# A change to a kernel

A Trainium2 kernel in raw Bass. Each change is traced through the code before it is run; then its result is given, and at the end why.

## The inputs

From the reference program:

~~~python
kernel_name = 'mk_xattn_seq_d4_seqx_r8_4c3444'
~~~

The reference program's inputs, by name, type and shape:

~~~text
x: float32 [8, 128, 256]
ctx_2048: float32 [8, 128, 256]
mask_BxS2_ik0: int32 [8, 128]
mask_BxS2_bf1: bool [8, 128]
mask_Bx1x2048_bf1: bool [8, 1, 256]
L0_xattn_Wqkv0: float32 [3072, 128]
L0_xattn_Wqkv1: float32 [3072, 128]
L0_xattn_Winj0: float32 [3072, 128]
L0_xattn_Winj1: float32 [3072, 128]
L0_xattn_Wo: float32 [128, 1024]
L0_xattn_bo: float32 [128]
L0_xattn_r_w_bias: float32 [16, 64]
L1_xattn_q_w: float32 [256, 256]
L1_xattn_q_b: float32 [256]
L1_xattn_kv_w: float32 [256, 512]
L1_xattn_kv_b: float32 [512]
L1_xattn_out_w: float32 [256, 256]
L1_xattn_out_b: float32 [256]
L1_xattn_postnorm_w: float32 [256]
L1_xattn_mlp_w1: float32 [256, 1024]
L1_xattn_mlp_b1: float32 [1024]
L1_xattn_mlp_w2: float32 [1024, 256]
L1_xattn_mlp_b2: float32 [256]
L2_xattn_ln1_w: float32 [256]
L2_xattn_ln1_b: float32 [256]
L2_xattn_q_w: float32 [256, 256]
L2_xattn_q_b: float32 [256]
L2_xattn_k_w: float32 [256, 256]
L2_xattn_k_b: float32 [256]
L2_xattn_v_w: float32 [256, 256]
L2_xattn_v_b: float32 [256]
L2_xattn_cproj_w: float32 [256, 256]
L2_xattn_cproj_b: float32 [256]
L2_xattn_ln2_w: float32 [256]
L2_xattn_ln2_b: float32 [256]
L2_xattn_fc_w: float32 [256, 1024]
L2_xattn_fc_b: float32 [1024]
L2_xattn_proj_w: float32 [1024, 256]
L2_xattn_proj_b: float32 [256]
L3_xattn_Wq: float32 [128, 128]
L3_xattn_bq: float32 [128]
L3_xattn_Wk: float32 [128, 128]
L3_xattn_bk: float32 [128]
L3_xattn_Wv: float32 [128, 128]
L3_xattn_bv: float32 [128]
~~~

## The kernel

This version passes the check below. Parts that the changes do not touch are left out, as marked.

~~~python
from contextlib import ExitStack
import concourse.bass as bass
from concourse import mybir
from concourse.alu_op_type import AluOpType as ALU
F32 = mybir.dt.float32
BF16 = mybir.dt.bfloat16
I32 = mybir.dt.int32
U8 = mybir.dt.uint8
ACT = mybir.ActivationFunctionType
AX_X = mybir.AxisListType.X
P = 128
B = 8
D = 256
NH = 16
HG = 4
NG = NH // HG
# ... lines 17 to 28 left out
NROWS = sum(n for _, n in ROWS.values())
STEPS = {0: 4, 1: 2, 2: 1, 3: 4}
# ... lines 31 to 48 stand in the diff
        "q3", "qp3"]
LAST = [u for u in BODY if u not in PROJ]
# ... lines 51 to 57 left out
def build(nc, z_in, ctxT_in, ctx_in, mask1, mask2, mask3, w0, wo, w1qk, w1v, w1o, w1a, w1b,
          w2qkv, w2o, w2a, w2b, w3, cols_in, rows_in, ident_in, hmask_in, sel_in, out):
    with ExitStack() as stack:
        def sb(name, shape, dt=F32):
            return stack.enter_context(nc.sbuf_tensor(name, shape, dt))
        def ps(name):
# ... lines 64 to 70 stand in the diff
        W0 = sb("W0", [P, 6, 4, 512])
        WO = sb("WO", [P, 8, P])
        W1QK = sb("W1QK", [P, 2, 2, D])
        W1V = sb("W1V", [P, 2, D])
        W1O = sb("W1O", [P, NG, D])
        W2QKV = sb("W2QKV", [P, 3, 2, D])
        W2O = sb("W2O", [P, NG, D])
        WA = sb("WA", [P, 2, 1024])
        WB = sb("WB", [P, 8, D])
        W3 = sb("W3", [P, 3, P])
        cols = sb("cols", [P, NCOLS])
# ... lines 82 to 90 stand in the diff
        A0 = work[:, 0:8 * D].rearrange("p (c l) -> p c l", l=D)
        Q12 = work[:, 0:NH * P].rearrange("p (h l) -> p h l", l=P)
        Q3 = work[:].rearrange("p (h l) -> p h l", l=D)
        X, T, G = (work[:, 1024 * i:1024 * i + 1024] for i in range(3))
# ... lines 95 to 100 left out
        K0 = sb("K0", [P, 8, D])
        K0b = sb("K0b", [P, 2, 2, D], BF16)
# ... lines 103 to 109 stand in the diff
        nmT0 = sb("nmT0", [P, 2, D], BF16)
        U3 = sb("U3", [P, NG, D])
        x0, lat, junk, rec = (U3[:, i, :] for i in range(4))
# ... lines 113 to 123 left out
        junk3 = Ax[:, 0:2, :].rearrange("p g k -> p (g k)")
# ... lines 125 to 131 left out
        stat = sb("stat", [P, 16])
        gate = sb("gate", [P, 3])
        half = sb("half", [P, 1])
# ... lines 135 to 144 left out
        m3 = sb("m3", [P, D])
        xm = sb("xm", [P, D])
        xn = xm
        stat3 = sb("stat3", [P, 4])
        C3 = sb("C3", [P, 4, D])
        scratch = nc.dram_tensor("scratch", [P, NG, D], F32, kind="Internal").ap()
# ... lines 151 to 156 left out
        ld_w0 = [sem(f"ld_w0_{i}") for i in range(6)]
        (ld_proj, ld_cols, ld_par, ld_rows, ld_wo, ld_w1, ld_w2, ld_w3, ld_mlp, ld_ctx, ld_res, ld_msk, ld_c3,
         st_u3, st_out) = (sem(n) for n in (
             "ld_proj", "ld_cols", "ld_par", "ld_rows", "ld_wo", "ld_w1", "ld_w2", "ld_w3", "ld_mlp", "ld_ctx",
             "ld_res", "ld_msk", "ld_c3", "st_u3", "st_out"))
        const_p, const_v = sem("const_p"), sem("const_v")
        mx_full = [sem(f"mx_full{i}") for i in range(2)]
        gp_full = [sem(f"gp_full{i}") for i in range(2)]
# ... lines 165 to 170 stand in the diff
             "Q0", "Qb", "K0", "V0", "A0", "x0", "x0T", "var0", "pow0", "latT", "lat", "hT", "qs",
             "Qx", "K1", "K1b", "V1", "K2",
             "K2b", "V2", "K3", "K3b", "v3", "V3", "Ax", "U3"))
        (s_res1, s_res2, s_xa, s_ssq, s_var, s_pow, s_xb, s_oT, s_X, s_sq, s_T, s_th, s_G, s_x1, s_x3) = (
            sem("s_" + n) for n in ("res1", "res2", "xa", "ssq", "var", "pow", "xb", "oT", "X", "sq", "T", "th",
                                    "G", "x1", "x3"))
        (s_msk, s_xm, s_nst, s_ninv, s_xn, s_v, s_std, s_o3) = (
            sem("s_" + n) for n in ("msk", "xm", "nst", "ninv", "xn", "v", "std", "o3"))
        v_step, p_step, f_step, v_apart, p_apart, n_apart = (
            sem(n) for n in ("v_step", "p_step", "f_step", "v_apart", "p_apart", "n_apart"))
        def is_first(b):
            return isinstance(b, int) and b == 0
# ... lines 183 to 201 left out
        by_tile = {"x0": s_x0,  "qs": s_qs, "K1": s_K1, "V1": s_V1,
                   "xa": s_xa, "oT": s_oT, "X": s_X, "K2": s_K2, "x1": s_x1, "V2": s_V2, "K3": s_K3,
                   "v3": s_v3, "x3": s_x3, "Q0": s_Q0, "K0": s_K0, "V0": s_V0}
# ... lines 205 to 207 left out
        def mx_bank_taken(b, n):
            L, g, u = MX_UNITS[n - 2]
# ... lines 210 to 222 stand in the diff
        def wait(eng, s, value):
            if isinstance(value, int) and value <= 0:
                return
            eng.wait_ge(s, value)
        class Apart:
            def __init__(self, eng, scratch, s, per_batch):
                self.eng, self.scratch, self.s, self.per_batch = eng, scratch, s, per_batch
            def begin(self, b):
                self.b, self.n = b, 0
            def wait(self, *waits):
                for s, v in waits:
                    wait(self.eng, s, v)
                wait(self.eng, self.s, self.b * self.per_batch + self.n)
                self.eng.tensor_tensor(self.scratch, half[:], half[:], ALU.add).then_inc(self.s, 1)
                self.n += 1
            def end(self):
                assert self.n == self.per_batch, self.n
        class Chain:
            def __init__(self, eng, s, per_batch):
                self.eng, self.s, self.per_batch = eng, s, per_batch
            def begin(self, b):
                self.b, self.n = b, 0
            def step(self, instruction, apart=None):
                instruction.then_inc(self.s, 1)
                self.n += 1
                if apart is not None:
                    apart.wait((self.s, self.b * self.per_batch + self.n))
                else:
                    self.eng.wait_ge(self.s, self.b * self.per_batch + self.n)
            def end(self):
                assert self.n == self.per_batch, self.n
# ... lines 254 to 294 left out
        def _(sp):
# ... lines 296 to 319 left out
            def body(b):
# ... lines 321 to 346 left out
                for half in range(2):
# ... lines 348 to 351 left out
                    for q in range(3):
                        for g in (2 * half, 2 * half + 1):
                            src = scratch.rearrange("(s r) g i -> g s r i", r=32)[g][:, 8 * q:8 * q + 8, :]
# ... lines 355 to 359 left out
        def _(pe):
            def project(name, o, k):
                bank, n = o.at(name)
# ... lines 363 to 367 left out
                if name[0] in "qk":
                    for c in range(2):
                        piece, at = divmod((2 * i + c + (8 if name[0] == "k" else 0)) * P, 512)
                        pe.wait_ge(ld_w0[piece], 16)
                        for s in range(2):
                            dst = GP[bank][:, c * D + s * P:c * D + s * P + P]
# ... lines 374 to 384 left out
            def maxima_pass(b, L, Kb, mrow, ready):
# ... lines 386 to 394 left out
                def maxima_pair(g, u):
# ... lines 396 to 398 left out
                    for s in range(2):
                        for i in range(2):
                            half = slice(64 * i, 64 * i + 64)
# ... lines 402 to 406 left out
                def maxima(g, u):
                    n = MX_UNITS.index((L, g, u))
                    dst = MX[n % 2]
# ... lines 410 to 412 left out
                    if mrow is not None:
                        keys = mrow.shape[1]
                        pe.matmul(dst[:].rearrange("p (a k) -> p a k", k=keys), sel[:, 0, :],
                                  mrow.unsqueeze(1).to_broadcast([P, 512 // keys, keys]), start=True, stop=False,
                                  skip_group_check=True)
# ... lines 418 to 449 left out
            def attention0(b, o, make, between):
                def scores(k):
# ... lines 452 to 455 left out
                    for r in range(2):
                        half = slice(64 * r, 64 * r + 64)
                        wait(pe, p_ready, SC_N * b + n - 1 + r)
                        pe.matmul(SC[r][:].rearrange("p (a l) -> p a l", l=D), sel[half, i, :],
                                  nmT0[half, g % 2, :].unsqueeze(1).to_broadcast([64, 2, D]),
                                  start=True, stop=False, skip_group_check=True)
                    for kc in range(2):
                        for r in range(2):
                            half = slice(64 * r, 64 * r + 64)
                            mm = pe.matmul(SC[r][:, kc * D:kc * D + D], K0[half, k, kc * P:kc * P + P],
                                           Q0[half, k, :], start=False, stop=True, skip_group_check=True)
# ... lines 467 to 495 stand in the diff
                        mm.then_inc(gp_full[bank], 1)
                for k in range(8):
                    for unit in order_of_maxima(0)[k]:
                        make(*unit)
# ... lines 500 to 518 stand in the diff
                    n = SC_BASE[L] + g * steps + u
                    heads, kc, w = unit_heads(L, g, u)
                    wait(pe, p_ready, SC_N * b + n - 1)
                    if u == 0:
                        pe.wait_ge(nmT_ready, shifts(b, L, g))
                    for j, h in enumerate(heads):
                        dst = SC[n % 2][:, j * w:j * w + w]
# ... lines 526 to 530 left out
                def pv(g, u):
                    n = SC_BASE[L] + g * steps + u
                    heads, kc, w = unit_heads(L, g, u)
                    m = PV_BASE[L] + (g // 2 if L == 3 else g)
                    pe.wait_ge(p_ready, SC_N * b + n + 1)
                    if u == 0 and (L < 3 or g % 2 == 0):
                        wait(pe, *pv_bank_taken(b, m))
                    at = w * (g % 2) if L == 3 else 0
                    for j, h in enumerate(heads):
                        s = 32 * (h % HG)
                        dst, v = PV[m % 2][s:s + 32, at:at + w], V(h, kc)
# ... lines 542 to 563 left out
            def body(b):
# ... lines 565 to 569 left out
                def begin(name, *ready):
                    bank, n = o.at(name)
                    pe.wait_ge(*o.bank_taken(name))
                    for s, v in ready:
                        pe.wait_ge(s, v)
                    return GP[bank], gp_full[bank]
# ... lines 576 to 587 left out
                def slots_out(name, W, which):
                    g, full = begin(name)
                    for s in range(NG):
                        pe.wait_ge(s_Ax, 8 * b + 4 * which + s + 1)
# ... lines 592 to 601 left out
                def mlp_out(name, which):
                    g, full = begin(name)
                    for f in range(8):
                        if f % 4 == 0:
                            pe.wait_ge(s_G, 4 * b + 2 * which + f // 4 + 1)
# ... lines 607 to 613 stand in the diff
                mm.then_inc(s_x0T, 1)
                fill("kp1", "kp2")
                heads_T("q1", W1QK[:, 0], lambda c: hT[:, c, P:D], P, (s_hT, b + 1), (ld_w1, 48))
                heads_T("k1", W1QK[:, 1], lambda c: hT[:, c, :], D, (ld_ctx, 32 * b + 32))
                def v1(name, kc):
                    g, full = begin(name)
                    for c in range(2):
                        mm = pe.matmul(g[:, 0:D], hT[:, c, kc * P:kc * P + P], W1V[:, c, :],
                                       start=(c == 0), stop=(c == 1))
# ... lines 623 to 629 stand in the diff
                    v1("v1c", 0)
# ... lines 631 to 633 left out
                attention(b, o, 1, make, lambda h: K1[:, h // 8, :], lambda h, n: Q12[:, h:h + n, :],
                          lambda h, kc: V1[:, kc, h, :], (s_V1, 2 * b + 2), amid=amid1)
# ... lines 636 to 677 left out
                attention(b, o, 3, make, lambda h: K3[:], lambda h, n: Q3[:, h % 12:h % 12 + n, :],
                          lambda h, kc: V3[:, kc, h, :],
                          (s_V3, b + 1), beside=beside, amid=lambda: fill("qp3"))
# ... lines 681 to 687 stand in the diff
            every_batch(body)
        @block.scalar
        def _(act):
            def take(o, name):
                bank, n = o.at(name)
                act.wait_ge(gp_full[bank], n + 1)
                return GP[bank]
            def project(name, o):
# ... lines 696 to 700 left out
                else:
                    s, w = divmod(i, 2)
                    act.activation(V0[:, s, w * 512:w * 512 + 512], g[:], ACT.Copy).then_inc(s_V0, 1)
            def shift_rows(b, L, g):
                n = MX_UNITS.index((L, g, "T"))
                w = D if L in (0, 3) else P
                act.wait_ge(mx_full[n % 2], b * (MX_N // 2) + n // 2 + 1)
# ... lines 708 to 714 left out
            def cast(b, L, g):
                j = 4 * L + g - 2
                k, j = (b - 1, j + 16) if j < 0 else (b, j)
                wait(act, mx_done, SC_N * k + SC_BASE[j // 4] + (j % 4 + 1) * STEPS[j // 4])
                dst = Qb[:, g % 2]
                if L == 0:
# ... lines 721 to 723 left out
                    dst, src = Qb[:, g % 2, 0:2, :], Q0[:, 2 * g:2 * g + 2, :]
                elif L == 3:
                    act.wait_ge(s_Qx, 11 * b + 8 + g)
                    src = Q3[:, HG * (g % 3):HG * (g % 3) + HG, :]
                else:
                    act.wait_ge(s_Qx, 11 * b + 4 * (L - 1) + g + 1)
                    dst, src = Qb[:, g % 2, :, 0:P], Q12[:, HG * g:HG * g + HG, :]
# ... lines 731 to 737 stand in the diff
                            shift_rows(b, 0, g)
                    if k == 0:
                        cast(b, 0, 2)
                    for n in (2 * k, 2 * k + 1):
# ... lines 742 to 751 stand in the diff
                    kc = unit_heads(L, *divmod(n, steps))[1]
# ... lines 753 to 760 stand in the diff
                if L in (1, 2):
# ... lines 762 to 800 left out
            def body(b):
# ... lines 802 to 848 left out
                def squares():
                    act.wait_ge(s_v3, b + 1)
                    act.activation(V3[:, :, :, 8:16], V3[:, :, :, 0:8], ACT.Square).then_inc(s_V3, 1)
                mlp(b, 1, lambda: None, lambda: (squares(), keys_bf16(K3[:], K3b[:], s_K3, s_K3b)))
                fill("vp3")
                def sums(i):
                    act.wait_ge(pv_done, SC_N * b + SC_BASE[3] + 8 * i + 8)
                    wait(act, st_u3, 32 * b)
                    act.activation(U3[:, 2 * i:2 * i + 2, :].rearrange("p g i -> p (g i)"), PV[(PV_BASE[3] + i) % 2][:],
                                   ACT.Copy).then_inc(s_U3, 1)
                act.wait_ge(s_qs, 3 * b + 3)
                for h in range(HG):
                    act.activation(Q3[:, h, :], qs[:], ACT.Copy, scale=hmask[:, 8 + h:9 + h])
                def after(n):
                    if n == 10:
                        sums(0)
                    if n in (8, 12, 14) and not is_last(b):
# ... lines 866 to 888 stand in the diff
                dve.wait_ge(gp_full[bank], n + 1)
                return GP[bank]
# ... lines 891 to 896 left out
            def maxima(b, L, g, u):
# ... lines 898 to 901 left out
                if L == 0:
                    for v in (u, u + 1):
                        n = MX_UNITS.index((0, g, v))
                        dve.wait_ge(mx_full[n % 2], b * (MX_N // 2) + n // 2 + 1)
# ... lines 906 to 911 left out
                dve.wait_ge(mx_full[n % 2], b * (MX_N // 2) + n // 2 + 1)
                if halves == 2:
                    dst, a = nm[:, g % 2, :, u], 2
                elif L == 2:
                    dst, a = nm[:, g // 2, g % 2, :], HG
                else:
                    a = HG // steps
                    dst = nm[:, g % 2, 0, a * u:a * u + a]
                dve.tensor_reduce(dst, MX[n % 2][:].rearrange("p (a k) -> p a k", a=a), AX_X, ALU.max,
                                  negate=True).then_inc(mx_done, 1)
            def attention0(b):
# ... lines 923 to 934 stand in the diff
                        amid()
# ... lines 936 to 938 left out
                for n in range(NG * STEPS[L]):
                    for unit in order_of_maxima(L)[n]:
# ... lines 941 to 956 stand in the diff
                dve.tensor_tensor(Ax[:, g, :], bank, den, ALU.mult).then_inc(s_Ax, 1)
            def queries(b, o, L, bias):
                g = take(o, f"q{L}")
                n = bias[2] - bias[1]
                dst, src = (t[:, 0:D].rearrange("p (c k) -> p c k", c=n) for t in (qs, g))
                dve.tensor_tensor(dst, src, colrange(*bias).unsqueeze(2).to_broadcast([P, n, D // n]), ALU.add)\
# ... lines 963 to 976 left out
            def mlp(b, o, names, bias, which):
                for i, name in enumerate(names):
                    g = take(o, name)
                    h = slice(512 * i, 512 * i + 512)
                    dve.tensor_tensor(X[:, h].rearrange("p (f k) -> p f k", k=P),
                                      g[:].rearrange("p (f k) -> p f k", k=P),
                                      colrange(bias, 4 * i, 4 * i + 4).unsqueeze(2).to_broadcast([P, 4, P]),
                                      ALU.add).then_inc(s_X, 1)
                for i in range(2):
                    h = slice(512 * i, 512 * i + 512)
                    dve.wait_ge(s_sq, 4 * b + 2 * which + i + 1)
                    dve.scalar_tensor_tensor(out=T[:, h], in0=T[:, h], scalar=1.0, in1=X[:, h], op0=ALU.add,
                                             op1=ALU.mult).then_inc(s_T, 1)
                for i in range(2):
                    h = slice(512 * i, 512 * i + 512)
                    dve.wait_ge(s_th, 4 * b + 2 * which + i + 1)
                    dve.scalar_tensor_tensor(out=G[:, h], in0=T[:, h], scalar=1.0, in1=X[:, h], op0=ALU.add,
                                             op1=ALU.mult).then_inc(s_G, 1)
            def layer_norm(b, src, ready, k, meanwhile=lambda: None):
                dve.wait_ge(*ready)
                chain.step(dve.bn_stats(stat[:, 8:14], src[:]), apart)
                chain.step(dve.bn_aggr(stat[:, 14:16], stat[:, 8:14]))
                dve.tensor_scalar(stat[:, 1:2], stat[:, 15:16], 1e-5, None, ALU.add).then_inc(s_var, 1)
                meanwhile()
                dve.wait_ge(s_pow, 3 * b + k)
# ... lines 1002 to 1022 stand in the diff
                apart.begin(b)
# ... lines 1024 to 1027 left out
                def v1(name, kc):
                    g = take(o, name)
# ... lines 1030 to 1037 stand in the diff
                                         op1=ALU.add).then_inc(s_x0, 1)
                dve.wait_ge(s_x0T, b + 1)
                g = PV[0]
# ... lines 1041 to 1046 left out
                dve.tensor_scalar(stat0[:, 16:18], stat0[:, 13:16:2], 1e-5, None, ALU.add).then_inc(s_var0, 1)
# ... lines 1048 to 1051 left out
                ins.then_inc(s_hT, 1)
# ... lines 1053 to 1061 left out
                dve.tensor_tensor(xa[:], g[:, 0:D], res1[:], ALU.add).then_inc(s_xa, 1)
                dve.wait_ge(s_ssq, b + 1)
                dve.tensor_scalar(stat[:, 1:2], stat[:, 0:1], 1.0 / D, 1e-6, ALU.mult, ALU.add).then_inc(s_var, 1)
                dve.wait_ge(s_pow, 3 * b + 1)
                dve.wait_ge(s_xa, 2 * b + 1)
# ... lines 1067 to 1074 stand in the diff
                                         op1=ALU.add).then_inc(s_x1, 1)
                def meanwhile():
                    g = take(o, "v2")
                    dve.tensor_tensor(V2[:, :, 0:16], g[:, 0:D].rearrange("p (h d) -> p h d", d=16),
                                      row("vb2").rearrange("p (h d) -> p h d", d=16), ALU.add).then_inc(s_V2, 1)
# ... lines 1080 to 1086 left out
                dve.tensor_tensor(xa[:], g[:, 0:D], res1[:], ALU.add).then_inc(s_xa, 1)
                layer_norm(b, xa, (s_xa, 2 * b + 2), 3)
                g = take(o, "v3")
                dve.tensor_tensor(V3[:, :, :, 0:8], g[:, 0:D].rearrange("p (c h d) -> p c h d", c=2, d=8),
                                  row("bv").rearrange("p (h d) -> p h d", d=8).unsqueeze(1)
                                  .to_broadcast([P, 2, NH, 8]), ALU.add).then_inc(s_v3, 1)
# ... lines 1093 to 1095 left out
                dve.scalar_tensor_tensor(out=x3[:], in0=g[:, 0:D], scalar=0.5, in1=res2[:], op0=ALU.mult,
                                         op1=ALU.add).then_inc(s_x3, 1)
                queries(b, o, 3, ("bq", 0, 1))
                dve.wait_ge(mx_done, SC_N * b + SC_BASE[2] + 3 * STEPS[2])
                for h in (0, 2):
                    block3(b, Qb[:, 0, h:h + 2], h).then_inc(s_Qb, 1)
                def steps3(n):
# ... lines 1103 to 1108 left out
                    if n == 3:
                        dve.wait_ge(sc_full, SC_N * b + SC_BASE[3] + 4)
                        block3(b, Q3[:, 0:HG, :], 3 * HG).then_inc(s_Qx, 1)
                    if not is_last(b):
# ... lines 1113 to 1120 stand in the diff
            dve.memset(nmT[:], 0.0)
            dve.memset(V1[:], 1.0)
# ... lines 1123 to 1130 left out
            for unit in early_maxima(None):
                maxima(0, 0, *unit)
# ... lines 1133 to 1144 stand in the diff
            def norm3(b):
                norm.begin(b)
                norm_apart.begin(b)
                pool.wait_ge(s_ninv, b + 1)
                norm.step(pool.tensor_tensor(stat3[:, 0:1], stat[:, 4:5], stat[:, 7:8], ALU.mult))
# ... lines 1150 to 1152 left out
                norm.step(pool.tensor_scalar(stat3[:, 1:2], stat3[:, 1:2], 0.0, 1e-5, ALU.max, ALU.add))
                norm.step(pool.tensor_tensor(stat3[:, 1:2], stat3[:, 1:2], half[:], ALU.pow), norm_apart)
                norm.step(pool.tensor_scalar(xn[:], xm[:], stat3[:, 0:1], stat3[:, 1:2], ALU.subtract, ALU.mult))
                pool.tensor_tensor(xn[:], xn[:], m3[:], ALU.mult).then_inc(s_xn, 1)
                norm.end()
# ... lines 1158 to 1171 stand in the diff
                        (b3row[0:1, :], m3row[0:1, :], NEG), (bcol[:, 0:1], m1col[:], NEG / 16),
                        (bcol[:, 2:3], m2col[:], NEG / 4), (bcol[:, 3:5], m3col[:], NEG * 8.0 ** -0.5)):
                    pool.tensor_scalar(dst, src, 0.0, value, ALU.is_equal, ALU.mult).then_inc(s_msk, 1)
                pool.wait_ge(s_var0, b + 1)
                pool.tensor_tensor(stat0[:, 18:20], stat0[:, 16:18], half[:].to_broadcast([P, 2]), ALU.pow)\
                    .then_inc(s_pow0, 1)
                pool.wait_ge(s_lat, b + 1)
                pool.tensor_tensor(res1[:], lat, row("ob1"), ALU.add).then_inc(s_res1, 1)
                pool.tensor_tensor(res2[:], lat, row("b2"), ALU.add).then_inc(s_res2, 1)
# ... lines 1181 to 1186 stand in the diff
                apart.wait((s_o3, b))
                pool.tensor_scalar(m3[:], m3row[:], 0.0, None, ALU.add).then_inc(s_msk, 1)
                power(b, 3)
                pool.tensor_tensor(res2[:], xa[:], row("pb"), ALU.add).then_inc(s_res2, 1)
                pool.wait_ge(s_x3, b + 1)
                pool.wait_ge(s_msk, N_MSK * (b + 1))
                pool.tensor_tensor(xm[:], x3[:], m3[:], ALU.mult).then_inc(s_xm, 1)
                apart.end()
            pool.memset(b1row[:], 0.0)
            pool.memset(b2row[:], 0.0)
# ... lines 1197 to 1211 stand in the diff
    return ident, hmask.astype(np.float32), sel
def kernel(**inputs):
    import numpy as np
# ... lines 1215 to 1237 left out
    ident, hmask, sel = launch_constants(np)
# ... lines 1239 to 1263 left out
~~~

## The check

Each version is built for the chip and then run in the instruction-level simulator with its race detector on. The run must end, and the outputs must be finite and agree with the reference within bounds. A version can fail by a data race, a semaphore race, a deadlock, NaN or inf, wrong values, a read of memory that it has not written, or a refusal by the build. The simulator fills memory that was never written with NaN and refuses most reads of bytes that still belong to an earlier tile.

## Change 1, to the kernel above

~~~diff
--- before.py
+++ after.py
@@ -31,18 +31,22 @@
 SC_BASE = {0: 0, 1: 16, 2: 24, 3: 28}
 SC_N = 44
 LAG = {1: 1, 2: 1, 3: 1}
-PV_BASE = {0: 0, 1: 10, 2: 14, 3: 18}
-PV_N = 20
-MX_UNITS = [(L, g, u) for L in (0, 1) for g in range(NG) for u in [*range(STEPS[L]), "T"]]
+PV_BASE = {0: 0, 1: 8, 2: 12, 3: 16}
+PV_N = 18
+PV0_AT = {0: 0, 1: 1, 2: 3, 3: 4}
+DEN_AT = {0: 2, 1: 5}
+MX_UNITS = [(0, g, u) for g in range(NG) for u in [*range(STEPS[0]), "T"]]
+MX_UNITS += [(0, m, u) for m in range(4) for u in ("B0", "B1")]
+MX_UNITS += [(1, g, u) for g in range(NG) for u in [*range(STEPS[1]), "T"]]
 MX_UNITS += [(2, 0, 0), (2, 1, 0), (2, 0, "T"), (2, 2, 0), (2, 3, 0), (2, 2, "T")]
 MX_UNITS += [(3, g, u) for g in range(NG) for u in [*range(STEPS[3]), "T"]]
 MX_N = len(MX_UNITS)
 SHIFTS = [(L, g) for L, g, u in MX_UNITS if u == "T"]
 SHIFT_N = len(SHIFTS)
 N_MSK = 7
-V_STEPS = 8 + 2 + 8 * 2 + 4
+V_STEPS = 2 + 8 * 2 + 4
 P_STEPS = 7
-F_STEPS = 7
+F_STEPS = 6
 PROJ = [f"qp{i}" for i in range(4)] + [f"kp{i}" for i in range(4)] + [f"vp{i}" for i in range(4)]
 BODY = ["wo", "kp0", "kp1", "kp2", "q1", "k1", "v1", "v1c", "qp0", "o1", "vp0", "oT", "vp1", "m0", "m1", "k2",
         "qp1", "w2", "kp3", "v2", "yT", "vp2", "q2", "qp2", "o2", "k3", "yT2", "v3", "n0", "n1", "vp3", "w4",
@@ -64,7 +68,8 @@
             return stack.enter_context(nc.psum_tensor(name, [P, 512], F32))
         def sem(name):
             return stack.enter_context(nc.semaphore(name))
-        MX = [ps(f"MX{i}") for i in range(2)]
+        MXP = stack.enter_context(nc.psum_tensor("MX", [P, 2, 512], F32))
+        MX = [MXP[:, i, :] for i in range(2)]
         SC = [ps(f"SC{i}") for i in range(2)]
         PV = [ps(f"PV{i}") for i in range(2)]
         GP = [ps(f"GP{i}") for i in range(2)]
@@ -82,9 +87,10 @@
         rows = sb("rows", [P, NROWS])
         ident = sb("ident", [P, P])
         identb = sb("identb", [P, P], BF16)
-        hmask = sb("hmask", [P, 8 + 16])
+        hmask = sb("hmask", [P, 8 + 16 + 128])
+        spread = hmask[:, 24:152].rearrange("p (i c) -> p i c", i=2)
         sel = sb("sel", [P, 2 * HG, P], BF16)
-        ones = sb("ones", [P, 64])
+        sums2 = sb("sums2", [P, 2, 32])
         stat0 = sb("stat0", [P, 20])
         work = sb("work", [P, 3 * HG * D])
         sel32 = work[:, 0:2 * HG * P].rearrange("p (h k) -> p h k", k=P)
@@ -103,7 +109,7 @@
         Qb = sb("Qb", [P, 2, HG, D], BF16)
         V0 = sb("V0", [P, 2, 1024])
         Pr = sb("Pr", [P, 4, 512])
-        Psum = sb("Psum", [P, 2, 512])
+        Psum = sb("Psum", [P, 4, 512])
         nm = sb("nm", [P, 2, 2, HG], BF16)
         nmT = sb("nmT", [P, 2, D], BF16)
         nm0 = sb("nm0", [P, 2, 2, P], BF16)
@@ -165,6 +171,7 @@
         sc_full, pv_done, den_done = sem("sc_full"), sem("pv_done"), sem("den_done")
         mx_done, nmT_ready, p_ready, ps_ready = (
             sem(n) for n in ("mx_done", "nmT_ready", "p_ready", "ps_ready"))
+        s_U0, s_R0, s_c3 = sem("s_U0"), sem("s_R0"), sem("s_c3")
         (s_Q0, s_Qb, s_K0, s_V0, s_A0, s_x0, s_x0T, s_var0, s_pow0, s_latT, s_lat, s_hT, s_qs,
          s_Qx, s_K1, s_K1b, s_V1, s_K2,
          s_K2b, s_V2, s_K3, s_K3b, s_v3, s_V3, s_Ax, s_U3) = (sem("s_" + n) for n in (
@@ -210,13 +217,19 @@
             k = b - 1 if n < 2 else b
             if u == "T":
                 return nmT_ready, SHIFT_N * k + SHIFTS.index((L, g)) + 1
+            if u in ("B0", "B1"):
+                return s_A0, 4 * k + g + 1
             return mx_done, SC_N * k + SC_BASE[L] + g * STEPS[L] + u + 1
         def pv_bank_taken(b, m):
             k, m = (b - 1, m + PV_N - 2) if m < 2 else (b, m - 2)
-            if m < 8:
-                return s_A0, 8 * k + m + 1
+            for i in range(4):
+                if m == PV0_AT[i]:
+                    return s_U0, 4 * k + i + 1
+            for i in range(2):
+                if m == DEN_AT[i]:
+                    return s_R0, 2 * k + i + 1
             if m < PV_BASE[1]:
-                return (s_hT, k + 1) if m == 8 else (s_lat, k + 1)
+                return (s_hT, k + 1) if m == 6 else (s_lat, k + 1)
             if m < PV_BASE[3]:
                 return s_Ax, 8 * k + m - PV_BASE[1] + 1
             return s_U3, 2 * k + m - PV_BASE[3] + 1
@@ -467,29 +480,53 @@
                             if kc == 1:
                                 mm.then_inc(sc_full, 1)
                 def pv(k):
+                    m, i = divmod(k, 2)
+                    bank = PV[PV0_AT[m] % 2]
                     pe.wait_ge(p_ready, SC_N * b + 2 * k + 2)
-                    wait(pe, *pv_bank_taken(b, k))
+                    if i == 0:
+                        wait(pe, *pv_bank_taken(b, PV0_AT[m]))
                     for kc in range(2):
                         for j in range(2):
                             h = 2 * k + j
-                            mm = pe.matmul(PV[k % 2][64 * j:64 * j + 64, 0:D], V0[:, kc, h * 64:h * 64 + 64],
+                            mm = pe.matmul(bank[64 * j:64 * j + 64, i * D:i * D + D], V0[:, kc, h * 64:h * 64 + 64],
                                            Pr[:, h % 4, kc * D:kc * D + D], start=(kc == 0), stop=(kc == 1),
                                            skip_group_check=True)
                             if kc == 1:
                                 mm.then_inc(pv_done, 1)
-                def denominator(c):
-                    pe.wait_ge(ps_ready, 8 * b + c + 1)
-                    for j in range(2):
-                        mm = pe.matmul(PV[c % 2][64 * j:64 * j + 64, D:2 * D], ones[:],
-                                       Psum[:, c % 2, j * D:j * D + D], start=True, stop=True,
-                                       skip_group_check=True)
+                def denominators(m):
+                    half, i = divmod(m, 2)
+                    bank = PV[DEN_AT[half] % 2]
+                    if i == 0:
+                        wait(pe, *pv_bank_taken(b, DEN_AT[half]))
+                    pe.wait_ge(ps_ready, 7 * b + min(2 * m + 2, 7))
+                    for j in range(4):
+                        dst = bank[32 * j:32 * j + 32, 0:D]
+                        if m == 3 and j >= 2:
+                            for kc in range(2):
+                                mm = pe.matmul(dst, sums2[:, i, :], Pr[:, j, kc * D:kc * D + D],
+                                               start=(i == 0), stop=True, skip_group_check=True)
+                        else:
+                            mm = pe.matmul(dst, sums2[:, i, :],
+                                           Psum[:, (2 * m + j // 2) % 4, j % 2 * D:j % 2 * D + D],
+                                           start=(i == 0), stop=True, skip_group_check=True)
                     mm.then_inc(den_done, 1)
+                def spread_out(m):
+                    n = MX_UNITS.index((0, m, "B0"))
+                    for i in range(2):
+                        wait(pe, *mx_bank_taken(b, n + i))
+                    pe.wait_ge(s_R0, 2 * b + m // 2 + 1)
+                    for j in range(4):
+                        mm = pe.matmul(MX[j // 2][64 * (j % 2):64 * (j % 2) + 64, 0:D],
+                                       spread[32 * j:32 * j + 32, m % 2, :], rec[32 * j:32 * j + 32, :],
+                                       start=True, stop=True, skip_group_check=True)
+                        if j % 2:
+                            mm.then_inc(mx_full[j // 2], 1)
                 def out_chunk(c):
                     bank, n = o.at("wo")
                     if c == 0:
                         pe.wait_ge(*o.bank_taken("wo"))
                         pe.wait_ge(ld_wo, 16)
-                    pe.wait_ge(s_A0, 8 * b + c + 1)
+                    pe.wait_ge(s_A0, 4 * b + c // 2 + 1)
                     mm = pe.matmul(GP[bank][:, 0:D], WO[:, c, :], A0[:, c, :], start=(c == 0), stop=(c == 7),
                                    skip_group_check=True)
                     if c == 7:
@@ -500,19 +537,23 @@
                     scores(k)
                     if k == 1:
                         pe.wait_ge(s_V0, 4 * b + 4)
+                    if k in (3, 7):
+                        denominators(k // 2 - 1)
                     if k >= 1:
                         pv(k - 1)
-                    if k >= 2:
-                        denominator(k - 2)
-                    if k >= 3:
-                        out_chunk(k - 3)
+                    if k == 4:
+                        denominators(1)
+                    if k >= 6:
+                        spread_out(k - 6)
                 pv(7)
-                denominator(6)
-                out_chunk(5)
-                denominator(7)
-                out_chunk(6)
+                denominators(3)
+                for c in range(4):
+                    out_chunk(c)
                 between()
-                out_chunk(7)
+                for m in (2, 3):
+                    spread_out(m)
+                for c in range(4, 8):
+                    out_chunk(c)
             def attention(b, o, L, make, K, Qf, V, v_ready, beside=None, amid=None):
                 steps = STEPS[L]
                 def scores(g, u):
@@ -607,7 +648,7 @@
                         mm = pe.matmul(g[:, 0:D], G[:, f * P:f * P + P], WB[:, f, :], start=(f == 0), stop=(f == 7))
                     mm.then_inc(full, 1)
                 attention0(b, o, maxima0(b), lambda: fill("kp0"))
-                wait(pe, *pv_bank_taken(b, 8))
+                wait(pe, *pv_bank_taken(b, 6))
                 pe.wait_ge(s_x0, b + 1)
                 for c in range(2):
                     mm = pe.transpose(PV[0][:, c * P:c * P + P], x0[:, c * P:c * P + P], ident[:])
@@ -623,7 +664,7 @@
                     mm.then_inc(full, 1)
                 v1("v1", 1)
                 def amid1():
-                    wait(pe, *pv_bank_taken(b, 9))
+                    wait(pe, *pv_bank_taken(b, 7))
                     for c in range(2):
                         mm = pe.transpose(PV[1][:, c * P:c * P + P], hT[:, c, P:D], ident[:])
                     mm.then_inc(s_latT, 1)
@@ -681,7 +722,7 @@
             for name in PROJ:
                 project(name, prologue, 0)
             pe.wait_ge(const_v, 2)
-            pe.wait_ge(const_p, 1)
+            pe.wait_ge(const_p, 3)
             pe.wait_ge(ld_par, 48)
             for unit in early_maxima(None):
                 maxima0(0)(*unit)
@@ -731,7 +772,16 @@
                 act.activation(dst, src, ACT.Copy).then_inc(s_Qb, 1)
             def early(b):
                 return [lambda: cast(b, 0, 0), lambda: cast(b, 0, 1), lambda: shift_rows(b, 0, 0)]
+            def moments3(b):
+                act.wait_ge(s_xm, b + 1)
+                for i, (src, func) in enumerate(((xm, ACT.Copy), (xm, ACT.Square), (m3, ACT.Copy))):
+                    act.activation(junk3, src[:], func, accum_out=stat[:, 4 + i:5 + i]).then_inc(s_nst, 1)
+                    act.wait_ge(s_nst, 3 * b + i + 1)
             def attention0(b):
+                def evacuate(m):
+                    act.wait_ge(pv_done, SC_N * b + 4 * m + 4)
+                    act.activation(A0[:, 2 * m:2 * m + 2, :].rearrange("p c l -> p (c l)"), PV[PV0_AT[m] % 2][:],
+                                   ACT.Copy).then_inc(s_U0, 1)
                 for k in range(8):
                     for g, u in order_of_maxima(0)[k]:
                         if u == "T":
@@ -742,10 +792,15 @@
                         act.wait_ge(sc_full, SC_N * b + n + 1)
                         wait(act, pv_done, SC_N * b + n - 3)
                         if n >= 4:
-                            act.wait_ge(ps_ready, 8 * b + (n - 4) // 2 + 1)
+                            act.wait_ge(ps_ready, 7 * b + (n - 4) // 2 + 1)
                         act.activation(Pr[:, n % 4, :], SC[n % 2][:], ACT.Exp, scale=0.125).then_inc(p_ready, 1)
+                    if k == 0 and not is_first(b):
+                        moments3(b - 1)
                     if k == 1:
                         cast(b, 0, 3)
+                    if k in (2, 4, 6):
+                        evacuate(k // 2 - 1)
+                evacuate(3)
             def attention(b, L, scale, after=None, amid=None, filling=None):
                 steps = STEPS[L]
                 def exp(n):
@@ -753,8 +808,8 @@
                     n += SC_BASE[L]
                     act.wait_ge(sc_full, SC_N * b + n + 1)
                     wait(act, pv_done, SC_N * b + n - 3)
-                    if 4 <= n < 20:
-                        act.wait_ge(ps_ready, 8 * b + (n - 4) // 2 + 1)
+                    if n in (16, 17):
+                        act.wait_ge(ps_ready, 7 * b + 7)
                     bias = {1: bcol[:, kc:kc + 1], 2: bcol[:, 2:3], 3: bcol[:, 3 + kc:4 + kc]}[L]
                     act.activation(Pr[:, n % 4, :], SC[n % 2][:], ACT.Exp, bias=bias, scale=scale)\
                         .then_inc(p_ready, 1)
@@ -866,23 +921,19 @@
                         early(b + 1)[(8, 12, 14).index(n)]()
                 attention(b, 3, 8.0 ** -0.5, after)
                 sums(1)
-                act.wait_ge(s_xm, b + 1)
-                for i, (src, func) in enumerate(((xm, ACT.Copy), (xm, ACT.Square), (m3, ACT.Copy))):
-                    act.activation(junk3, src[:], func, accum_out=stat[:, 4 + i:5 + i]).then_inc(s_nst, 1)
-                    act.wait_ge(s_nst, 3 * b + i + 1)
             for name in PROJ[4:]:
                 project(name, prologue)
             act.wait_ge(const_v, 2)
-            act.wait_ge(const_p, 1)
+            act.wait_ge(const_p, 3)
             act.wait_ge(ld_cols, 16)
             for step in early(0):
                 step()
             every_batch(body)
+            moments3(B - 1)
             std3(B - 1)
         @block.vector
         def _(dve):
             chain = Chain(dve, v_step, V_STEPS)
-            ending = Chain(dve, f_step, F_STEPS)
             apart = Apart(dve, gate[:, 1:2], v_apart, 11)
             def take(o, name):
                 bank, n = o.at(name)
@@ -923,12 +974,16 @@
                 for k in range(8):
                     for unit in order_of_maxima(0)[k]:
                         maxima(b, 0, *unit)
-                    if k == 2:
+                    if k == 3 and not is_first(b):
+                        end3(b - 1)
+                    if k == 5:
                         wait(dve, st_u3, 32 * b)
-                    if k >= 2:
-                        quotient0(b, k - 2)
-                    if k == 5 and not is_first(b):
-                        end3(b - 1)
+                        reciprocals0(b, 0)
+                    if k >= 6:
+                        quotient0(b, k - 6)
+                reciprocals0(b, 1)
+                quotient0(b, 2)
+                quotient0(b, 3)
             def attention(b, L, after_step=None, amid=lambda: None):
                 for g, u in order_of_maxima(L)[-1]:
                     if (g, u) == (0, "T"):
@@ -941,16 +996,23 @@
                         maxima(b, L, *unit)
                     if after_step:
                         after_step(n)
-            def quotient0(b, c):
-                dve.wait_ge(den_done, 8 * b + c + 1)
-                wait(dve, s_Ax, 8 * b) if c == 0 else dve.wait_ge(s_A0, 8 * b + c)
-                chain.step(dve.reciprocal(rec, PV[c % 2][:, D:2 * D]))
-                dve.tensor_tensor(A0[:, c, :], PV[c % 2][:, 0:D], rec, ALU.mult).then_inc(s_A0, 1)
+            def reciprocals0(b, half):
+                dve.wait_ge(den_done, 4 * b + 2 * half + 2)
+                if half:
+                    dve.wait_ge(s_A0, 4 * b + 2)
+                dve.reciprocal(rec, PV[DEN_AT[half] % 2][:, 0:D]).then_inc(s_R0, 1)
+            def quotient0(b, m):
+                n = MX_UNITS.index((0, m, "B0"))
+                for i in range(2):
+                    dve.wait_ge(mx_full[i], b * (MX_N // 2) + n // 2 + 1)
+                dve.wait_ge(s_U0, 4 * b + m + 1)
+                dve.tensor_tensor(A0[:, 2 * m:2 * m + 2, :], MXP[:, :, 0:D], A0[:, 2 * m:2 * m + 2, :], ALU.mult)\
+                    .then_inc(s_A0, 1)
             def quotient(b, L, g):
                 bank = PV[(PV_BASE[L] + g) % 2][:, 0:P]
                 used = NG * (L - 1) + g
                 den = rec[:, g % 2 * P:g % 2 * P + P]
-                apart.wait((s_Ax, 8 * b + used - 1) if used > 1 else (s_A0, 8 * b + 8),
+                apart.wait((s_Ax, 8 * b + used - 1) if used > 1 else (s_A0, 4 * b + 4),
                            (pv_done, SC_N * b + SC_BASE[L] + (g + 1) * STEPS[L]))
                 chain.step(dve.stream_shuffle(den, bank, [16 + r % 16 for r in range(32)]))
                 chain.step(dve.reciprocal(den, den))
@@ -1002,21 +1064,10 @@
                 dve.tensor_scalar(xb[:], src[:], stat[:, 14:15], stat[:, 2:3], ALU.subtract, ALU.mult)\
                     .then_inc(s_xb, 1)
             def end3(b):
-                ending.begin(b)
+                dve.wait_ge(s_nst, 3 * b + 3)
+                dve.reciprocal(stat[:, 7:8], stat[:, 6:7]).then_inc(s_ninv, 1)
                 dve.wait_ge(ld_c3, 16 * 3 * NG * (b + 1))
-                ending.step(dve.reciprocal(C3[:, 2, :], C3[:, 2, :]))
-                ending.step(dve.tensor_tensor(C3[:, 0, :], C3[:, 0, :], C3[:, 2, :], ALU.mult))
-                ending.step(dve.tensor_tensor(C3[:, 1, :], C3[:, 1, :], C3[:, 2, :], ALU.mult))
-                ending.step(dve.tensor_tensor(C3[:, 2, :], C3[:, 0, :], C3[:, 0, :], ALU.mult))
-                ending.step(dve.tensor_tensor(C3[:, 1, :], C3[:, 1, :], C3[:, 2, :], ALU.subtract))
-                dve.tensor_scalar(C3[:, 1, :], C3[:, 1, :], 0.0, None, ALU.max).then_inc(s_v, 1)
-            def output3(b):
-                dve.wait_ge(s_std, b + 1)
-                dve.wait_ge(s_xn, b + 1)
-                ending.step(dve.tensor_tensor(C3[:, 3, :], C3[:, 3, :], xn[:], ALU.mult))
-                ending.step(dve.tensor_tensor(C3[:, 3, :], C3[:, 3, :], C3[:, 0, :], ALU.add))
-                dve.tensor_tensor(C3[:, 3, :], C3[:, 3, :], m3[:], ALU.mult).then_inc(s_o3, 1)
-                ending.end()
+                dve.reciprocal(C3[:, 2, :], C3[:, 2, :]).then_inc(s_c3, 1)
             def body(b):
                 o = order_of(b)
                 chain.begin(b)
@@ -1030,8 +1081,6 @@
                     dve.tensor_tensor(V1[:, kc, :, 0:16], g[:, 0:D].rearrange("p (h d) -> p h d", d=16),
                                       row("vb1").rearrange("p (h d) -> p h d", d=16), ALU.add).then_inc(s_V1, 1)
                 attention0(b)
-                for c in (6, 7):
-                    quotient0(b, c)
                 dve.wait_ge(ld_res, 16 * b + 16)
                 g = take(o, "wo")
                 dve.scalar_tensor_tensor(out=x0, in0=g[:, 0:D], scalar=col("bo"), in1=zR[:], op0=ALU.add,
@@ -1067,8 +1116,6 @@
                 dve.tensor_scalar(xb[:], xa[:], stat[:, 2:3], None, ALU.mult).then_inc(s_xb, 1)
                 mlp(b, o, ("m0", "m1"), "b1", 0)
                 fill("qp1")
-                if not is_first(b):
-                    output3(b - 1)
                 g = take(o, "w2")
                 dve.wait_ge(s_res2, 2 * b + 1)
                 dve.scalar_tensor_tensor(out=x1[:], in0=g[:, 0:D], scalar=0.5, in1=res2[:], op0=ALU.mult,
@@ -1113,8 +1160,6 @@
                         for unit in early_maxima(n):
                             maxima(b + 1, 0, *unit)
                 attention(b, 3, steps3)
-                dve.wait_ge(s_nst, 3 * b + 3)
-                dve.reciprocal(stat[:, 7:8], stat[:, 6:7]).then_inc(s_ninv, 1)
                 chain.end()
                 apart.end()
             dve.memset(nm0[:], 0.0)
@@ -1133,12 +1178,27 @@
             dve.wait_ge(ld_rows, 16)
             every_batch(body)
             end3(B - 1)
-            output3(B - 1)
         @block.gpsimd
         def _(pool):
             apart = Apart(pool, gate[:, 0:1], p_apart, 2)
             norm = Chain(pool, p_step, P_STEPS)
             norm_apart = Apart(pool, gate[:, 2:3], n_apart, 2)
+            ending = Chain(pool, f_step, F_STEPS)
+            def end3(b):
+                ending.begin(b)
+                pool.wait_ge(s_c3, b + 1)
+                ending.step(pool.tensor_tensor(C3[:, 0, :], C3[:, 0, :], C3[:, 2, :], ALU.mult))
+                ending.step(pool.tensor_tensor(C3[:, 1, :], C3[:, 1, :], C3[:, 2, :], ALU.mult))
+                ending.step(pool.tensor_tensor(C3[:, 2, :], C3[:, 0, :], C3[:, 0, :], ALU.mult))
+                ending.step(pool.tensor_tensor(C3[:, 1, :], C3[:, 1, :], C3[:, 2, :], ALU.subtract))
+                pool.tensor_scalar(C3[:, 1, :], C3[:, 1, :], 0.0, None, ALU.max).then_inc(s_v, 1)
+            def output3(b):
+                pool.wait_ge(s_std, b + 1)
+                pool.wait_ge(s_xn, b + 1)
+                ending.step(pool.tensor_tensor(C3[:, 3, :], C3[:, 3, :], xn[:], ALU.mult))
+                ending.step(pool.tensor_tensor(C3[:, 3, :], C3[:, 3, :], C3[:, 0, :], ALU.add))
+                pool.tensor_tensor(C3[:, 3, :], C3[:, 3, :], m3[:], ALU.mult).then_inc(s_o3, 1)
+                ending.end()
             def power(b, k):
                 pool.wait_ge(s_var, 3 * b + k)
                 pool.tensor_tensor(stat[:, 2:3], stat[:, 1:2], half[:], ALU.pow).then_inc(s_pow, 1)
@@ -1158,14 +1218,16 @@
                 norm_apart.end()
             def body(b):
                 apart.begin(b)
-                for c in range(8):
+                for c in range(7):
                     n = 2 * c
                     pool.wait_ge(p_ready, SC_N * b + n + 2)
-                    wait(pool, den_done, 8 * b + c - 1)
+                    wait(pool, den_done, 4 * b + max(c // 2 - 1, 0))
                     two = Pr[:, n % 4:n % 4 + 2, :]
-                    pool.tensor_tensor(Psum[:, c % 2, :].rearrange("p (a l) -> p a l", l=D), two[:, :, 0:D],
+                    pool.tensor_tensor(Psum[:, c % 4, :].rearrange("p (a l) -> p a l", l=D), two[:, :, 0:D],
                                        two[:, :, D:2 * D], ALU.add)\
                         .then_inc(ps_ready, 1)
+                if not is_first(b):
+                    end3(b - 1)
                 apart.wait((ld_msk, 112 * b + 112))
                 for dst, src, value in (
                         (b1row[0:1, 0:P], m1row[0:1, :], NEG), (b2row[0:1, :], m2row[0:1, :], NEG),
@@ -1181,6 +1243,8 @@
                 if not is_first(b):
                     norm3(b - 1)
                 power(b, 1)
+                if not is_first(b):
+                    output3(b - 1)
                 power(b, 2)
                 pool.wait_ge(s_x1, b + 1)
                 pool.tensor_tensor(res1[:], x1[:], row("cb"), ALU.add).then_inc(s_res1, 1)
@@ -1197,15 +1261,22 @@
             pool.memset(b3row[:], 0.0)
             pool.memset(bcol[:], 0.0)
             pool.memset(half[:], -0.5)
-            pool.memset(ones[:], 1.0).then_inc(const_p, 1)
+            pool.memset(sums2[:], 0.0).then_inc(const_p, 1)
             pool.wait_ge(const_p, 1)
+            for i in range(2):
+                pool.memset(sums2[:, i, i::2], 1.0).then_inc(const_p, 1)
+            pool.wait_ge(const_p, 3)
             pool.wait_ge(ld_rows, 16)
             every_batch(body)
             norm3(B - 1)
+            end3(B - 1)
+            output3(B - 1)
 def launch_constants(np):
     ident = np.eye(P, dtype=np.float32)
     p = np.arange(P)
-    hmask = np.concatenate([p[:, None] // 16 == np.arange(8)[None], p[:, None] // 8 == np.arange(16)[None]], axis=1)
+    spread = [np.repeat(p[:, None] % 32 == i, 64, axis=1) for i in range(2)]
+    hmask = np.concatenate([p[:, None] // 16 == np.arange(8)[None], p[:, None] // 8 == np.arange(16)[None], *spread],
+                           axis=1)
     sel = np.zeros((P, 2 * HG, P), np.float32)
     for h in range(2 * HG):
         sel[h, h] = sel[64 + h, h] = 1.0
~~~

### Trace

1. Hunks in order.
 - Constants: PV_BASE/PV_N renumbered (18 uses), PV0_AT and DEN_AT added, eight B0/B1 units put in MX_UNITS, V_STEPS and F_STEPS lowered.
 - MX becomes two slices of one two-bank tensor MXP. hmask grows by 128 columns (`spread`), `ones` becomes `sums2`, Psum has 4 slots.
 - Semaphores s_U0, s_R0, s_c3 are added; `mx_bank_taken` and `pv_bank_taken` are rewritten.
 - PE: pv packs two pairs per bank; `denominators`, `spread_out` and a new order; const_p 3.
 - ACT: `evacuate` writes A0, `moments3` moves into the next batch, ps_ready counts become 7 per batch.
 - DVE: `reciprocals0`, `quotient0`, a shorter `end3`; `output3` removed.
 - Pool: 7 Psum sums, `end3` and `output3` added, sums2 memsets. Host: spread columns.

2. MX numbering. Layer 0 has 4·5 = 20 units (0..19), B units are 20..27, layer 1 has 12, layer 2 has 6, layer 3 has 20: 66, even, so MX_N//2 = 33 per bank. B0 is even (bank 0), B1 odd (bank 1). `mm.then_inc(mx_full[j // 2], 1)` fires at j = 1 and j = 3, one per bank. Unit 20 waits on unit 18, (0,3,3), via mx_done 16; unit 21 on the T via nmT_ready; unit 22 on s_A0 4b+1; unit 28 on s_A0 4b+4. Could a layer-0 unit be made after spread_out(0) at k = 6? `order_of_maxima` is left out, but scores(6) needs group 3's shifts and precedes spread_out(0), so the unit order holds.

3. PV banks. Bank 0: use 0 (pv 0,1), 2 (den 0,1), 4 (pv 6,7), 6 (x0T). Bank 1: 1 (pv 2,3), 3 (pv 4,5), 5 (den 2,3), 7 (latT). Taken(b,0) is use 16 of b−1: s_U3 2b−1; taken(b,1): 2b. Taken 2 → s_U0 4b+1, 3 → 4b+2, 4 → s_R0 2b+1, 5 → s_U0 4b+3, 6 → 4b+4, 7 → s_R0 2b+2, 8 → s_hT, 9 → s_lat, 10 → s_Ax 8b+1. PE order: den(0) at k=3, den(1) at k=4, pv(6) at k=8−1=7, each after its release. Every use names its releaser.

4. Accumulation bits. pv(1) starts a group in columns 256:512 of the bank holding pv(0)'s finished result; the Trainium skill's PSUM page says `first_mm` clears bits, not data, so pv(0)'s columns stay. den(0) starts at each of four quadrants, den(1) uses start=False. Does anything start in bank 0 between? pv(2) and pv(3) go to bank 1. Between den(2) and den(3), pv(6), pv(7) go to bank 0. The partial sums survive.

5. Denominator values. sums2[:, i, i::2] = 1 puts m even in even rows of each 32-row group and m odd in odd rows, so all 128 rows are positive before the reciprocal. Head 4m+j lies in Psum slot (2m+j//2)%4, the slot Pool writes for c = 2m+j//2. For m=3, j=2,3, Pr slots 2,3 hold heads 14,15. spread picks row 32j + m%2 and copies it to 64 rows at 64·(j%2) of MX[j//2], which matches A0 chunk 2m+j//2. pv(k) lands in chunk k. Values agree.

6. Psum and Pr reuse. Pool c=4,5 wait den_done 4b+1, c=6 waits 4b+2, c=0..3 wait 4b; these cover each slot's last reader. ACT n=4..15 waits ps_ready up to 6, n=16,17 waits 7. Could exp 18 overwrite Pr slot 2 while den(3) reads it, pv_done having fired earlier? It also needs sc_full 19, from a layer-1 score issued after den(3). The Trainium skill's TensorE page states matmuls complete in program order, so den(3) is over.

7. rec. It is U3[:, 3]. The first reciprocal waits `st_u3, 32 * b`, so U3 of the previous batch is stored. The second waits s_A0 4b+2: quotient0(1) needed mx_full from spread_out(1), so both PE reads are done. Layer 1's quotient waits s_A0 4b+4. Closed.

8. A0 by ACT. work also holds Q3 of batch b−1; evacuate(0) waits pv_done 44b+4, which PE reaches only after all earlier reads of Q3. quotient0 waits s_U0, reads one PSUM tensor and one SBUF tensor; out_chunk waits s_A0 4b+c//2+1.

9. Waiting cycles. ACT k=2 evacuate needs pv(1), issued in PE's k=2 after scores(2). PE k=6 spread_out(0) needs DVE k=5, which needs den(1) from PE k=4. DVE k=6 quotient0(0) needs PE k=6. PE k=7 den(2) needs evacuate(2) at ACT k=6, which needs pv(5) from PE k=6. At the tail, out_chunk(0..3) need quotients 0,1; spread_out(2) needs reciprocals0(1), needing den_done 4b+4, already issued. No ring.

10. Ending moved. ACT moments3(b−1) at k=0 needs s_xm b, Pool's last act of body(b−1). DVE k=3 needs s_nst 3b and ld_c3. Pool end3 after c=6 needs s_c3. Steps: 4 + 2 = F_STEPS 6; V_STEPS loses exactly eight quotient0 steps. s_v goes to std3, whose place in body is left out, but not inside the printed attention0. norm3(b−1) waits s_ninv; output3 waits s_xn and s_std; the m3 rewrite waits s_o3 b. For the last batch: norm3, end3, output3 after moments3(B−1), with no circular need.
 junk3 lies in Ax; DVE passes s_nst 3b at k=3, before layer 1 writes Ax.

11. Semaphore const_p. The first increment is waited on before the two others, and readers of sums2 wait 3. The two strided memsets touch different i. hmask is loaded by left-out lines; PE's ld_par 48 fits three constant loads but cannot be confirmed.

12. Row tiles. spread_out j=0 and j=1 use rows 0 and 32 into bank MX[0], at output partitions 0–63 and 64–127. Do they collide? The Trainium skill's PSUM page quotes AWS barring different row tiles from one bank at once, while its measured error was for one bank × quadrant. These are different quadrants; the start partitions used here, 0/32/64/96 for the 32-row inputs and 0 and 64 for the outputs, are legal. Some doubt stays.

13. Space: PSUM stays 8 banks. SBUF grows 4096 + 512 bytes; the total cannot be formed.

14. No fault follows from the printed lines. The riskiest access is rec and the MX pair crossing DVE, PE and DVE, closed by s_R0, mx_full and s_A0. The residual doubts are the row tiles and the unseen loads. The forecast is a pass.

Verdict before the run: it passes the check (chance of passing: 77 in 100).

### Result

The version passed the check. It also gave the right result on a Trainium2 chip.

## Why change 1 passed

A near version deadlocked:

~~~text
DeadlockException: Deadlock detected!
simulate(): machine quiescent with 29 timeline(s) still parked — deadlock:
  core 0 I-10566: parked on SemWait { wait: SyncWait { sync_type: semaphore, id: 143, ant_name: Some("s_x0T"), wait_mode: sem_ge_imm, wait_value: Some(1), wait_reg: None }, receive_overhead_ns: 7 }
  core 0 I-12962: parked on SemWait { wait: SyncWait { sync_type: semaphore, id: 144, ant_name: Some("s_var0"), wait_mode: sem_ge_imm, wait_value: Some(1), wait_reg: None }, receive_overhead_ns: 35 }
[cut]
~~~

From that version to this one:

~~~diff
--- before.py
+++ after.py
@@ -649,5 +649,5 @@
                     mm.then_inc(full, 1)
                 attention0(b, o, maxima0(b), lambda: fill("kp0"))
-                wait(pe, *pv_bank_taken(b, 8))
+                wait(pe, *pv_bank_taken(b, 6))
                 pe.wait_ge(s_x0, b + 1)
                 for c in range(2):
@@ -665,5 +665,5 @@
                 v1("v1", 1)
                 def amid1():
-                    wait(pe, *pv_bank_taken(b, 9))
+                    wait(pe, *pv_bank_taken(b, 7))
                     for c in range(2):
                         mm = pe.transpose(PV[1][:, c * P:c * P + P], hT[:, c, P:D], ident[:])
~~~

The place that could most easily have broken is the bank wait before the x0 transposes. `PV_BASE[1]` falls from 10 to 8, so the transposes into `PV[0]` and `PV[1]` become uses 6 and 7. `pv_bank_taken` names the use two earlier.

The passing line `wait(pe, *pv_bank_taken(b, 6))` gives 4, which is `PV0_AT[3]`, so PE waits for `s_U0` 4b+4. `evacuate(3)` raises that after `pv(7)`, with no need of the transposes. Use 7 gives `DEN_AT[1]`, so `s_R0` 2b+2.

The near version kept 8. That gives 6, which is in neither table and is below 8, so PE waits for `s_hT` b+1. DVE raises `s_hT` only after `dve.wait_ge(s_x0T, b + 1)`, and `s_x0T` comes from the transposes behind PE's wait: a ring in the first batch.

The message shows a wait for `s_x0T` 1, likely DVE, and one for `s_var0` 1, likely Pool, which DVE feeds after that point. The PE wait on `s_hT` is not in the printed part. The kept 9 would have waited for `s_lat`; PE would not have got that far.

The deciding rule is in the code: a wait must not name a signal that depends on the instruction behind it. Before the change, 8 gave `s_A0` 8k+7, which was safe.

The trace in hindsight. The forecast was right. Step 3 decided it: it maps use 6 to `s_U0` 4b+4 and use 7 to `s_R0` 2b+2, and 8 to `s_hT`.

It did not quote the two renumbered PE waits, and step 9 left the x0 transposes out of its search for rings, which is where the near version hung.

Steps 2, 10 and 11 rested partly on left-out lines: `order_of_maxima`, the place of std3, and the hmask load. The simulator pass and the right chip result settle these for the tested run. Step 12's doubt about row tiles in one bank did not show as a fault on the chip in that run; the measured error that step 12 cites is for one bank and quadrant.

To carry over. When a change renumbers the uses of a shared PSUM bank, evaluate every literal passed to its release function and check that the signal returned is raised before, not after, the instruction that waits.
